# A change to a kernel

A Trainium2 kernel in raw Bass for eight cores. Each change is traced through the code before it is run; then its result is given, and at the end why.

## The inputs

From the reference program:

~~~python
kernel_name = 'mk_sandwich_d1_jaxref_1024_da24b4'
~~~

The reference program's inputs, by name, type and shape, before any split over the cores:

~~~text
L0_attn_input_sequence: float32 [16, 4096, 1024]
L0_attn_steps_raw: float32 [256]
L0_attn_G_raw: float32 [256]
L0_attn_A_raw: float32 [256]
L0_attn_B_mat: float32 [256, 1024, 2]
L0_attn_C_mat: float32 [1024, 256, 2]
L0_attn_D_vec: float32 [1024]
L0_ffn_w1: float32 [4096, 1024]
L0_ffn_b1: float32 [4096]
L0_ffn_w2: float32 [1024, 4096]
L0_ffn_b2: float32 [1024]
~~~

## The kernel

This version passes the check below. Parts that the changes do not touch are left out, as marked.

~~~python
import numpy as np
from contextlib import ExitStack
import concourse.bass as bass
import concourse.mybir as mybir
from concourse.bass_utils import run_bass_kernel_spmd
F32 = mybir.dt.float32
BF16 = mybir.dt.bfloat16
FP8 = mybir.dt.float8e4
AF = mybir.ActivationFunctionType
ALU = mybir.AluOpType
H = 1024
P = 256
HF = 4096
T = 512
EPS = 1e-5
NSLOT = 7
NEARLY = 24
SCRATCH = 1024
class Tally:
    def __init__(self):
        self.n = 0
        self.at = {}
        self.final = False
    def did(self, *name):
        self.n += 1
        if name:
            self.at[name] = self.n
        return self.n
    def __getitem__(self, name):
        if not isinstance(name, tuple):
            name = (name,)
        return self.at[name] if self.final else self.at.get(name, 0)
class Dry:
    def op(self, *args, **kwargs):
        return self
    wait_ge = then_inc = copy = matmul = transpose = activation = dma_start = op
    tensor_copy = tensor_tensor = tensor_scalar = tensor_relu = reciprocal = memset = op
    tensor_tensor_scan = scalar_tensor_tensor = bn_stats = bn_aggr = tensor_reduce = op
def build_program(nc: bass.Bass, L=4096, SEQS=2):
    NCH = L // T
    NU = NCH * SEQS
    d_x = nc.dram_tensor("x", [SEQS, L, H], F32, kind="ExternalInput").ap()
    d_steps = nc.dram_tensor("steps_raw", [P], F32, kind="ExternalInput").ap()
    d_G = nc.dram_tensor("G_raw", [P], F32, kind="ExternalInput").ap()
    d_A = nc.dram_tensor("A_raw", [P], F32, kind="ExternalInput").ap()
    d_B = nc.dram_tensor("B_mat", [P, H, 2], F32, kind="ExternalInput").ap()
    d_C = nc.dram_tensor("C_mat", [H, P, 2], F32, kind="ExternalInput").ap()
    d_D = nc.dram_tensor("D_vec", [H], F32, kind="ExternalInput").ap()
    d_w1 = nc.dram_tensor("w1", [HF, H], F32, kind="ExternalInput").ap()
    d_b1 = nc.dram_tensor("b1", [HF], F32, kind="ExternalInput").ap()
    d_w2 = nc.dram_tensor("w2", [H, HF], F32, kind="ExternalInput").ap()
    d_b2 = nc.dram_tensor("b2", [H], F32, kind="ExternalInput").ap()
    d_id = nc.dram_tensor("ident", [128, 128], F32, kind="ExternalInput").ap()
    d_out = nc.dram_tensor("out", [SEQS, L, H], F32, kind="ExternalOutput").ap()
    s_w1 = nc.dram_tensor("scr_w1", [8, 128, 8 * 512], FP8, kind="Internal").ap()
    es = ExitStack()
    with es:
        def sb(name, shape, dt):
            return es.enter_context(nc.sbuf_tensor(name, shape, dt))
        cB = sb("cB", [128, 8 * 512], BF16)
        cC = sb("cC", [128, 4 * H], BF16)
        gab = sb("gab", [128, 4 * T], F32)
        gG = sb("gG", [128, 4 * T], F32)
        drep = sb("drep", [128, H], BF16)
        b2rep = sb("b2rep", [128, H], F32)
        a2rep = sb("a2rep", [128, H], F32)
        b1col = sb("b1col", [128, 32], F32)
        a1col = sb("a1col", [128, 32], F32)
        a2acc = sb("a2acc", [128, 32], F32)
        a2col = sb("a2col", [128, 8], F32)
        id16 = sb("id16", [128, 128], BF16)
        id32 = sb("id32", [128, 128], F32)
        w1r = [sb(f"w1r{r}", [128, 8 * 512], FP8) for r in range(3)]
        w2r = sb("w2r", [128, 32 * H], FP8)
        gel = sb("gel", [128, 32 * T], BF16)
        XS = sb("xs", [128, NSLOT * H], F32)
        xl = [sb(f"xl{r}", [128, H], F32) for r in range(2)]
        pool = [sb(f"pool{r}", [128, H], F32) for r in range(3)]
        n1tm = sb("n1tm", [128, 4 * H], BF16)
        n1fm = sb("n1fm", [128, 8 * T], BF16)
        n2fm = sb("n2fm", [128, 8 * T], BF16)
        n2tm = [sb(f"n2tm{r}", [128, H], BF16) for r in range(2)]
        U = sb("u", [128, 4 * T], F32)
        ys = sb("ys", [128, 4 * T], BF16)
        raw = sb("raw", [128, 4 * 12], F32)
        mv = sb("mv", [128, 16 * 2], F32)
        te = sb("te", [128, 16], F32)
        rsn = sb("rsn", [128, 16 * 2], F32)
        mhalf = sb("mhalf", [128, 2], F32)
        half = sb("half", [128, 2], F32)
        wst = [sb(f"wst{r}", [128, H], F32) for r in range(3)]
        pv = sb("pv", [128, 48], F32)
        cAT = sb("cAT", [128, 4], F32)
        cST = sb("cST", [128, 4], F32)
        cBT = sb("cBT", [128, 4], F32)
        dlc = [sb(f"dlc{s}", [128, 4], F32) for s in range(SEQS)]
        dls = [sb(f"dls{s}", [128, 4], F32) for s in range(SEQS)]
        pce = sb("pce", [128, 4], F32)
        pse = sb("pse", [128, 4], F32)
        tt1 = sb("tt1", [128, 4], F32)
        tt2 = sb("tt2", [128, 4], F32)
        tt3 = sb("tt3", [128, 4], F32)
        tt4 = sb("tt4", [128, 4], F32)
        pb = [es.enter_context(nc.psum_tensor(f"pb{r}", [128, 512], F32)) for r in range(2)]
        pcm = [es.enter_context(nc.psum_tensor(f"pc{r}", [128, 1024], F32)) for r in range(2)]
        ptf = [es.enter_context(nc.psum_tensor(f"pt{r}", [128, 512], F32)) for r in range(2)]
        pt = [p.ap().bitcast(BF16) for p in ptf]
        def sem(name):
            return es.enter_context(nc.semaphore(name))
        pe_done = sem("pe_done")
        dve_done = sem("dve_done")
        act_done = sem("act_done")
        gp_done = sem("gp_done")
        d_par = sem("d_par")
        d_BC = [sem("d_B"), sem("d_C")]
        d_wst = [sem(f"d_wst{r}") for r in range(12)]
        d_w1w = [sem(f"d_w1w{r}") for r in range(3)]
        d_w1s = [sem(f"d_w1r{r}") for r in range(3)]
        d_xl = [sem(f"d_xl{r}") for r in range(2)]
        d_xs = [sem(f"d_xs{r}") for r in range(NSLOT)]
        d_st = [sem(f"d_st{r}") for r in range(NSLOT)]
        d_t1 = sem("d_t1")
        d_t3 = [sem(f"d_t3{r}") for r in range(2)]
        E_, V_, A_, G_ = Tally(), Tally(), Tally(), Tally()
        stageF = gel.ap().bitcast(F32)
        bcF = w2r.ap().bitcast(F32)
        slots8 = XS.ap().bitcast(FP8)
        BANK = {}
        def stage(j):
            if j < 32:
                return stageF[:, (j % 8) * H:(j % 8 + 1) * H]
            return wst[j % 4][:, :] if j % 4 < 3 else pool[2][:, :]
        def staged(j):
            return (d_wst[j % 8], 16 * (j // 8 + 1)) if j < 32 else (d_wst[8 + j % 4], 16 * ((j - 32) // 4 + 1))
        def turned(p):
            return slots8[:, (4 + p % 3) * 4 * H:(5 + p % 3) * 4 * H]
        def by_dve(j):
            return j >= 32 and j % 2 == 0
        def slot(u, m):
            k = (4 * u + m) % NSLOT
            return XS[:, k * H:(k + 1) * H]
        def dram_tile(d, u, m):
            c, s = u // SEQS, u % SEQS
            return d[s, c * T + m * 128:c * T + (m + 1) * 128, :]
        def bps(v, b):
            return pcm[b % 2][:, 0:512] if v == 1 else pb[b % 2][:, :]
        PIX = (0, 1, 0, 2)
        PV = {"steps_raw": 0, "G_raw": 2, "A_raw": 4}
        for k, nme in enumerate(("steps", "S", "r2", "r", "rinv", "alpha", "tau", "cth", "s2th",
                                 "w2cr", "fscale", "tmpa", "tmpb", "ns2", "ss2", "rc")):
            PV[nme] = 6 + 2 * k
        def pva(nme):
            return pv[:, PV[nme]:PV[nme] + 2]
        def pvh(nme, h):
            return pv[:, PV[nme] + h:PV[nme] + h + 1]
        def sp_program(e):
            def load_xl(v, i):
                k = 4 * v + i
                if k >= 6:
                    e.wait_ge(act_done, A_["ap", 1, (k - 2) // 4, (k - 2) % 4])
                e.dma_start(out=xl[k % 2][:, :], in_=dram_tile(d_x, v, i)).then_inc(d_xl[k % 2], 16)
            def load_xs(v, m):
                k = 4 * v + m
                if k >= NSLOT:
                    e.wait_ge(d_st[k % NSLOT], 16 * (k // NSLOT))
                elif k >= 4:
                    e.wait_ge(d_w1w[k - 4], 16 * len(range(k - 4, 8, 3)))
                e.dma_start(out=slot(v, m), in_=dram_tile(d_x, v, m)).then_inc(d_xs[k % NSLOT], 16)
            def store(u, m):
                k = (4 * u + m) % NSLOT
                e.wait_ge(dve_done, V_["out", u, m])
                e.dma_start(out=dram_tile(d_out, u, m), in_=slot(u, m)).then_inc(d_st[k], 16)
            def load_w(j):
                back = j - 8 if j < 32 else j - 4
                if j == 35:
                    e.wait_ge(dve_done, V_["x1", 0, 3])
                elif j >= 36 and by_dve(back):
                    e.wait_ge(dve_done, V_["wabs", back])
                elif 8 <= j < 32 or j >= 36:
                    e.wait_ge(act_done, A_["wabs", back])
                src = (d_w1[j * 128:(j + 1) * 128, :] if j < 32 else
                       d_w2[(j - 32) // 4 * 128:((j - 32) // 4 + 1) * 128, (j % 4) * 1024:(j % 4 + 1) * 1024])
                e.dma_start(out=stage(j), in_=src).then_inc(staged(j)[0], 16)
            def keep_w1(p):
                e.wait_ge(act_done, A_["wsgn", 4 * p + 3, 1])
                e.dma_start(out=s_w1[p, :, :], in_=turned(p)).then_inc(d_w1w[p % 3], 16)
            def load_w1(n):
                if n >= 8 * NU:
                    return
                if n >= 3:
                    e.wait_ge(pe_done, E_["f1", (n - 3) // 8, ((n - 3) % 8) * 4 + 3])
                if n < 8:
                    e.wait_ge(d_w1w[n % 3], 16 * (n // 3 + 1))
                e.dma_start(out=w1r[n % 3][:, :], in_=s_w1[n % 8, :, :]).then_inc(d_w1s[n % 3], 16)
            def turn1(w, i):
                e.wait_ge(act_done, A_["ap", 1, w, i])
                if i == 0:
                    e.wait_ge(pe_done, E_["bu", w - 1, 3])
                e.dma_start(out=n1fm.ap().rearrange("q (k j) -> q k j", k=8)[:, :, i * 128:(i + 1) * 128],
                            in_=n1tm[:, i * H:(i + 1) * H], transpose=True).then_inc(d_t1, 16)
            def turn3(v, m):
                e.wait_ge(act_done, A_["ap", 2, v, m])
                if m == 0:
                    e.wait_ge(pe_done, E_["f1", v - 1, 31])
                e.dma_start(out=n2fm.ap().rearrange("q (k j) -> q k j", k=8)[:, :, m * 128:(m + 1) * 128],
                            in_=n2tm[m % 2][:, :], transpose=True).then_inc(d_t3[m % 2], 16)
            e.dma_start(out=id32[:, :], in_=d_id).then_inc(d_par, 16)
            e.dma_start(out=pool[0][0:2, 0:128], in_=d_steps.rearrange("(h p) -> h p", p=128)).then_inc(d_par, 16)
            e.dma_start(out=pool[0][2:4, 0:128], in_=d_G.rearrange("(h p) -> h p", p=128)).then_inc(d_par, 16)
            e.dma_start(out=pool[0][4:6, 0:128], in_=d_A.rearrange("(h p) -> h p", p=128)).then_inc(d_par, 16)
            e.dma_start(out=pool[0][32:64, 0:128], in_=d_b1.rearrange("(a p) -> a p", p=128)).then_inc(d_par, 16)
            e.dma_start(out=pool[2][0:1, :], in_=d_D[None, :]).then_inc(d_par, 16)
            e.dma_start(out=XS[0:1, 6 * H:7 * H], in_=d_b2[None, :]).then_inc(d_par, 16)
            for m in range(4):
                load_xs(0, m)
            for h in range(2):
                e.dma_start(out=bcF[:, h * 2048:(h + 1) * 2048],
                            in_=d_B[h * 128:(h + 1) * 128, :, :].rearrange("p h t -> p (h t)")).then_inc(d_BC[0], 16)
            for j in range(8):
                load_w(j)
            e.dma_start(out=bcF[:, 4096:8192].rearrange("p (db qt) -> p db qt", db=8),
                        in_=d_C.rearrange("(db p) q t -> p db (q t)", p=128)).then_inc(d_BC[1], 16)
            for j in range(8, 32):
                load_w(j)
                if j % 4 == 3 and j >= 11:
                    keep_w1((j - 11) // 4)
                if j >= 27 and j < 30:
                    load_w1(j - 27)
            if NU > 1:
                load_xl(1, 0)
                load_xl(1, 1)
            for j in range(32, 64):
                if j == 35:
                    keep_w1(6)
                load_w(j)
                if j == 35:
                    keep_w1(7)
                if j in (36, 39, 44, 49, 54, 59):
                    load_w1((36, 39, 44, 49, 54, 59).index(j) + 3)
                if j == 35 and NU > 1:
                    load_xl(1, 2)
                if j == 36 and NU > 1:
                    load_xl(1, 3)
                if j in (37, 38, 42, 43) and NU > 1:
                    turn1(1, (37, 38, 42, 43).index(j))
                if j in (45, 46, 47) and NU > 1:
                    load_xs(1, j - 45)
            for n in (9, 10):
                load_w1(n)
            if NU > 2:
                load_xl(2, 0)
                load_xl(2, 1)
                load_xl(2, 2)
                load_xl(2, 3)
                turn1(2, 0)
                turn1(2, 1)
            if NU > 1:
                turn3(1, 0)
                turn3(1, 1)
            if NU > 2:
                turn1(2, 2)
                turn1(2, 3)
            if NU > 1:
                turn3(1, 2)
            store(0, 0)
            if NU > 1:
                load_xs(1, 3)
                turn3(1, 3)
            store(0, 1)
            for u in range(1, NU):
                v, w = u + 1, u + 2
                store(u - 1, 2)
                if v < NU:
                    load_xs(v, 0)
                store(u - 1, 3)
                load_w1(8 * u + 3)
                if w < NU:
                    load_xl(w, 0)
                    load_xl(w, 1)
                if v < NU:
                    load_xs(v, 1)
                load_w1(8 * u + 4)
                if v < NU:
                    load_xs(v, 2)
                for p in range(5, 8):
                    load_w1(8 * u + p)
                if w < NU:
                    load_xl(w, 2)
                    load_xl(w, 3)
                for p in range(8, 11):
                    load_w1(8 * u + p)
                if w < NU:
                    turn1(w, 0)
                    turn1(w, 1)
                if v < NU:
                    turn3(v, 0)
                    turn3(v, 1)
                if w < NU:
                    turn1(w, 2)
                    turn1(w, 3)
                if v < NU:
                    turn3(v, 2)
                store(u, 0)
                if v < NU:
                    load_xs(v, 3)
                    turn3(v, 3)
                store(u, 1)
            store(NU - 1, 2)
            store(NU - 1, 3)
            for k in range(NSLOT):
                e.wait_ge(d_st[k], 16 * len(range(k, 4 * NU, NSLOT)))
        def gp_program(e):
            def ln(L_, v, m):
                k = 4 * (L_ - 1) + m
                e.wait_ge(dve_done, V_["s", L_, v, m])
                if v >= 1:
                    e.wait_ge(act_done, A_["ap", L_, v - 1, m])
                e.tensor_scalar(te[:, k:k + 1], mv[:, 2 * k + 1:2 * k + 2], EPS, None,
                                ALU.add, ALU.bypass).then_inc(gp_done, 1)
                e.wait_ge(gp_done, G_.did())
                e.tensor_tensor(rsn[:, 2 * k:2 * k + 1], te[:, k:k + 1], mhalf[:, 0:1], ALU.pow).then_inc(gp_done, 1)
                e.wait_ge(gp_done, G_.did())
                e.tensor_scalar(rsn[:, 2 * k + 1:2 * k + 2], mv[:, 2 * k:2 * k + 1], rsn[:, 2 * k:2 * k + 1], -1.0,
                                ALU.mult, ALU.mult).then_inc(gp_done, 1)
                G_.did("ln", L_, v, m)
            e.memset(mhalf[:, :], -0.5).then_inc(gp_done, 1)
            G_.did()
            e.memset(half[:, :], 0.5).then_inc(gp_done, 1)
            e.wait_ge(gp_done, G_.did())
            e.wait_ge(dve_done, V_["r2"])
            e.tensor_tensor(pva("r"), pva("r2"), half[:, :], ALU.pow).then_inc(gp_done, 1)
            G_.did("r")
            e.tensor_tensor(pva("rinv"), pva("r2"), mhalf[:, :], ALU.pow).then_inc(gp_done, 1)
            G_.did("rinv")
            for m in range(4):
                ln(1, 0, m)
            ln(3, 0, 0)
            ln(3, 0, 1)
            ln(3, 0, 2)
            ln(2, 0, 0)
            ln(3, 0, 3)
            ln(2, 0, 1)
            ln(2, 0, 2)
            ln(2, 0, 3)
            if NU > 1:
                for i in range(4):
                    ln(1, 1, i)
                ln(3, 1, 0)
                ln(3, 1, 1)
                ln(2, 1, 0)
                ln(3, 1, 2)
                ln(3, 1, 3)
            if NU > 2:
                ln(1, 2, 0)
                ln(1, 2, 1)
            if NU > 1:
                ln(2, 1, 1)
                ln(2, 1, 2)
            ln(4, 0, 0)
            if NU > 2:
# ... lines 361 to 390 left out
        def pe_program(e):
            used = []
            wn = [0]
            def bank(*name):
                n = len(used)
                if n >= 2 and used[n - 2][0] == "w":
                    e.wait_ge(act_done, A_[("wsgn",) + used[n - 2][1:]])
                elif n >= 2 and used[n - 2][0] in ("cB", "cC") or n >= 2 and used[n - 2][:2] == ("t1", 0):
                    e.wait_ge(act_done, A_[("evac",) + used[n - 2]])
                elif n >= 2:
                    e.wait_ge(dve_done, V_[("evac",) + used[n - 2]])
                used.append(name)
                BANK[name] = n % 2
                return n % 2
            def eight(srcs, *name):
                b = bank(*name)
                for k in range(8):
                    tr = e.transpose(pt[b][:, k * 128:(k + 1) * 128], srcs[k], id16[:, :])
                tr.then_inc(pe_done, 1)
                E_.did(*name)
            def four(srcs, *name):
                b = bank(*name)
                for k in range(4):
                    tr = e.transpose(ptf[b][:, k * 128:(k + 1) * 128], srcs[k], id32[:, :])
                tr.then_inc(pe_done, 1)
                E_.did(*name)
            def pump(n):
                for j in range(wn[0], min(64, wn[0] + n)):
                    e.wait_ge(*staged(j))
                    s = stage(j)
                    for h in range(2):
                        four([s[:, (4 * h + k) * 128:(4 * h + k + 1) * 128] for k in range(4)], "w", j, h)
                wn[0] = min(64, wn[0] + n)
            def t1(v, i):
                e.wait_ge(act_done, A_["ap", 1, v, i])
                eight([n1tm[:, i * H + k * 128:i * H + (k + 1) * 128] for k in range(8)], "t1", v, i)
            def t3(v, m):
                e.wait_ge(act_done, A_["ap", 2, v, m])
                eight([n2tm[m % 2][:, k * 128:(k + 1) * 128] for k in range(8)], "t3", v, m)
            def b_group(v, b):
                if b == 0 and v == 0:
                    e.wait_ge(act_done, A_["evac", "t1", 0, 3])
                elif b == 0:
                    e.wait_ge(d_t1, 64 * v)
                if b >= 2:
                    e.wait_ge(dve_done, V_["u", v, b - 2])
                elif v == 1:
                    e.wait_ge(dve_done, V_["mix", 0, b + 2])
                elif v >= 2:
                    e.wait_ge(act_done, A_["gelu", v - 2, 30 + b])
                    if v == 2:
                        e.wait_ge(dve_done, V_["a2rep"])
                for k in range(8):
                    mm = e.matmul(bps(v, b), cB[:, k * 512 + b * 128:k * 512 + (b + 1) * 128],
                                  n1fm[:, k * T:(k + 1) * T], start=(k == 0), stop=(k == 7))
                mm.then_inc(pe_done, 1)
                E_.did("bu", v, b)
            def c_tile(v, m):
                if m == 0:
                    e.wait_ge(dve_done, V_["ys", v, 3])
                if m >= 2:
                    e.wait_ge(dve_done, V_["mix", v, m - 2])
                elif v >= 2:
                    e.wait_ge(dve_done, V_["evA", v - 2, 2 + m])
                elif v == 1:
                    e.wait_ge(dve_done, V_["u", 1, 2 + m])
                else:
                    e.wait_ge(act_done, A_["b2rep"])
                for kb in range(4):
                    for ng in range(2):
                        mm = e.matmul(pcm[m % 2][:, ng * 512:(ng + 1) * 512],
                                      ys[:, kb * T + m * 128:kb * T + (m + 1) * 128],
                                      cC[:, kb * H + ng * 512:kb * H + (ng + 1) * 512],
                                      start=(kb == 0), stop=(kb == 3))
                mm.then_inc(pe_done, 1)
                E_.did("c", v, m)
            def ffn1(u, hb):
                g = 8 * u + hb // 4
                hbq = hb % 4
                if hbq == 0:
                    e.wait_ge(d_w1s[g % 3], 16 * (g // 3 + 1))
                if hb >= 2:
                    e.wait_ge(act_done, A_["gelu", u, hb - 2])
                elif u == 0:
                    e.wait_ge(dve_done, V_["u", 0, 2 + hb])
                elif u + 1 < NU:
                    e.wait_ge(dve_done, V_["u", u + 1, 2 + hb])
                elif u >= 2:
                    e.wait_ge(act_done, A_["gelu", u - 1, 30 + hb])
                else:
                    e.wait_ge(dve_done, V_["a2rep"])
                if hb == 0 and u == 0:
                    e.wait_ge(dve_done, V_["evac", "t3", 0, 3])
                elif hb == 0:
                    e.wait_ge(d_t3[0], 32 * u)
                    e.wait_ge(d_t3[1], 32 * u)
                w = w1r[g % 3]
                for k in range(8):
                    mm = e.matmul(pb[hb % 2][:, :], w[:, k * 512 + hbq * 128:k * 512 + (hbq + 1) * 128],
                                  n2fm[:, k * T:(k + 1) * T], start=(k == 0), stop=(k == 7))
                mm.then_inc(pe_done, 1)
                E_.did("f1", u, hb)
            def ffn2(u, m, hb):
                if hb == 0:
                    if m == 0:
                        e.wait_ge(act_done, A_["gelu", u, 29])
                    if m >= 2:
                        e.wait_ge(dve_done, V_["evA", u, m - 2])
                    elif u + 1 < NU:
                        e.wait_ge(dve_done, V_["mix", u + 1, 2 + m])
                    elif u >= 1:
                        e.wait_ge(dve_done, V_["evA", u - 1, 2 + m])
                if m == 0 and hb >= 30:
                    e.wait_ge(act_done, A_["gelu", u, hb])
                for ng in range(2):
                    mm = e.matmul(pcm[m % 2][:, ng * 512:(ng + 1) * 512],
                                  gel[:, hb * T + m * 128:hb * T + (m + 1) * 128],
                                  w2r[:, hb * H + ng * 512:hb * H + (ng + 1) * 512],
                                  start=(hb == 0), stop=(hb == 31), skip_group_check=True)
                if hb == 31:
                    mm.then_inc(pe_done, 1)
                    E_.did("f2", u, m)
            e.wait_ge(d_par, 112)
            e.transpose(pcm[0][:, 0:6], pool[0][0:6, 0:128], id32[0:6, 0:6]).then_inc(pe_done, 1)
            E_.did("ptr")
            e.transpose(pcm[1][:, 0:32], pool[0][32:64, 0:128], id32[32:64, 32:64]).then_inc(pe_done, 1)
            E_.did("b1tr")
            e.wait_ge(dve_done, V_["drow"])
            e.wait_ge(dve_done, V_["b1col"])
            for ng in range(2):
                mm = e.matmul(pcm[1][:, ng * 512:(ng + 1) * 512], ys[0:1, 1024:1152], ys[0:1, ng * 512:(ng + 1) * 512],
                              start=True, stop=True)
            mm.then_inc(pe_done, 1)
            E_.did("drep")
            for ng in range(2):
                mm = e.matmul(pcm[0][:, ng * 512:(ng + 1) * 512], pool[0][0:1, 128:256],
                              XS[0:1, 6 * H + ng * 512:6 * H + (ng + 1) * 512], start=True, stop=True)
            mm.then_inc(pe_done, 1)
            E_.did("b2rep")
            bview = n2fm.ap().rearrange("q (pb h t) -> q pb h t", pb=2, t=2)
            cview = bcF[:, 4096:8192].rearrange("q (db pq t) -> q db pq t", db=8, t=2)
            def b_turn(t_, pbk):
                e.wait_ge(act_done, A_["b16", pbk])
                eight([bview[:, pbk, hb * 128:(hb + 1) * 128, t_] for hb in range(8)], "cB", t_ * 2 + pbk)
            t1(0, 0)
            t1(0, 1)
            b_turn(0, 0)
            b_turn(0, 1)
            t1(0, 2)
            t1(0, 3)
            b_turn(1, 0)
            b_turn(1, 1)
            for b in range(2):
                b_group(0, b)
            pump(8)
            e.wait_ge(d_BC[1], 16)
            for kphi in range(4):
                for h in range(2):
                    four([cview[:, 4 * h + db, (kphi % 2) * 128:(kphi % 2 + 1) * 128, kphi // 2] for db in range(4)],
                         "cC", kphi, h)
            pump(2)
            b_group(0, 2)
            pump(2)
            b_group(0, 3)
            pump(8)
            c_tile(0, 0)
            c_tile(0, 1)
            pump(1)
            c_tile(0, 2)
            pump(1)
            c_tile(0, 3)
            pump(1)
            t3(0, 0)
            t3(0, 1)
            pump(NEARLY - 23)
            t3(0, 2)
            t3(0, 3)
            for hb in range(32):
                ffn1(0, hb)
                pump(2 if hb % 4 == 0 else 1)
                if NU > 1:
                    if hb in (15, 16, 18, 20):
                        b_group(1, (15, 16, 18, 20).index(hb))
                    if hb in (27, 28, 30, 31):
                        c_tile(1, (27, 28, 30, 31).index(hb))
            for m in range(4):
                for hb in range(32):
                    ffn2(0, m, hb)
                    if m == 0 and hb == 20:
                        e.wait_ge(dve_done, V_["dia"])
                        e.wait_ge(act_done, A_["gelu", 0, 31])
                        for ng in range(2):
                            mm = e.matmul(pb[ng][:, :], wst[1][:, 0:128], wst[0][:, ng * 512:(ng + 1) * 512],
                                          start=True, stop=True)
                        mm.then_inc(pe_done, 1)
                        E_.did("a2rep")
                    if NU > 2:
                        if m == 2 and hb in (4, 16):
                            b_group(2, (4, 16).index(hb))
                        if m == 3 and hb in (0, 12):
                            b_group(2, 2 + (0, 12).index(hb))
            for u in range(1, NU):
                v, w = u + 1, u + 2
                for hb in range(32):
                    ffn1(u, hb)
                    if v < NU and hb in (8, 10, 16, 18):
                        c_tile(v, (8, 10, 16, 18).index(hb))
                for m in range(4):
                    for hb in range(32):
                        ffn2(u, m, hb)
                        if w < NU:
                            if m == 1 and hb in (8, 20):
                                b_group(w, (8, 20).index(hb))
                            if m == 2 and hb in (4, 16):
                                b_group(w, 2 + (4, 16).index(hb))
        def act_program(e):
            wn = [0]
            def pump(n):
                for j in range(wn[0], min(64, wn[0] + n)):
                    for h in range(2):
                        if j < 32:
                            p, hbq = j // 4, j % 4
                            if hbq == 0 and p >= 3 and h == 0:
                                e.wait_ge(d_w1w[p % 3], 16 * (p // 3))
                            elif j < 12 and hbq == 0 and h == 0:
                                e.wait_ge(pe_done, E_["b2rep"])
                            dst = turned(p).rearrange("q (k j) -> q k j", k=8)[:, 4 * h:4 * h + 4, hbq * 128:(hbq + 1) * 128]
                        else:
                            db, q = (j - 32) // 4, j % 4
                            if j == 32 and h == 0:
                                e.wait_ge(pe_done, E_["cC", 3, 1])
                            dst = w2r.ap().rearrange("q (b d) -> q b d", b=32)[:, q * 8 + 4 * h:q * 8 + 4 * h + 4,
                                                                             db * 128:(db + 1) * 128]
                        e.wait_ge(pe_done, E_["w", j, h])
                        e.activation(dst, ptf[BANK.get(("w", j, h), 0)][:, :].rearrange("q (k j) -> q k j", k=4), AF.Sign,
                                     saturate=False).then_inc(act_done, 1)
                        A_.did("wsgn", j, h)
                    if by_dve(j):
                        continue
                    if j < 32:
                        e.activation(stage(j), stage(j), AF.Abs, scale=1.0 / H,
                                     accum_out=a1col[:, j:j + 1]).then_inc(act_done, 1)
                    else:
                        e.activation(stage(j), stage(j), AF.Abs, accum_out=a2acc[:, j - 32:j - 31]).then_inc(act_done, 1)
                    A_.did("wabs", j)
                wn[0] = min(64, wn[0] + n)
            def t1_out(v, i):
                e.wait_ge(pe_done, E_["t1", v, i])
                e.copy(n1fm.ap().rearrange("q (k j) -> q k j", k=8)[:, :, i * 128:(i + 1) * 128],
                       pt[BANK.get(("t1", v, i), 0)].rearrange("q (k j) -> q k j", k=8)).then_inc(act_done, 1)
                A_.did("evac", "t1", v, i)
            def b_out(k):
                e.wait_ge(pe_done, E_["cB", k])
                e.copy(cB.ap().rearrange("q (k j) -> q k j", k=8)[:, :, k * 128:(k + 1) * 128],
                       pt[BANK.get(("cB", k), 0)].rearrange("q (k j) -> q k j", k=8)).then_inc(act_done, 1)
                A_.did("evac", "cB", k)
            def c_out(k, h):
                e.wait_ge(pe_done, E_["cC", k, h])
                e.activation(cC[:, k * H + h * 512:k * H + (h + 1) * 512], ptf[BANK.get(("cC", k, h), 0)][:, :], AF.Identity,
                             scale=-1.0 if k >= 2 else 1.0).then_inc(act_done, 1)
                A_.did("evac", "cC", k, h)
            def b_scale(h):
                e.wait_ge(dve_done, V_["fscale"])
                e.wait_ge(d_BC[0], 32)
                e.activation(n2fm[:, h * 2048:(h + 1) * 2048], bcF[:, h * 2048:(h + 1) * 2048], AF.Identity,
                             scale=pvh("fscale", h)).then_inc(act_done, 1)
                A_.did("b16", h)
            def apply(L_, v, m, dst, src):
                k = 4 * (L_ - 1) + m
                e.wait_ge(gp_done, G_["ln", L_, v, m])
                e.activation(dst, src, AF.Identity, scale=rsn[:, 2 * k:2 * k + 1],
                             bias=rsn[:, 2 * k + 1:2 * k + 2]).then_inc(act_done, 1)
                A_.did("ap", L_, v, m)
            def n1(v, i):
                if v >= 1:
                    e.wait_ge(dve_done, V_["mix", v - 1, i])
                apply(1, v, i, n1tm[:, i * H:(i + 1) * H], slot(0, i) if v == 0 else xl[(4 * v + i) % 2][:, :])
            def n2(v, m):
                if m >= 2 and v >= 1:
                    e.wait_ge(d_t3[m % 2], 32 * v - 16)
                elif v >= 2:
                    e.wait_ge(d_t3[m % 2], 32 * (v - 1))
                elif m >= 2:
                    e.wait_ge(pe_done, E_["t3", 0, m - 2])
                elif v == 1:
                    e.wait_ge(pe_done, E_["t3", 0, m + 2])
                apply(2, v, m, n2tm[m % 2][:, :], slot(v, m))
            def mixed(v, m):
                apply(3, v, m, pool[PIX[m]][:, :], pool[PIX[m]][:, :])
            def last(u, m):
                apply(4, u, m, pool[m % 2][:, :], pool[m % 2][:, :])
            def gelu(u, hb):
                e.wait_ge(pe_done, E_["f1", u, hb])
                if u == 0:
                    e.wait_ge(act_done, A_["wabs", 24 + hb // 4])
                e.activation(gel[:, hb * T:(hb + 1) * T], pb[hb % 2][:, :], AF.Gelu, bias=b1col[:, hb:hb + 1],
                             scale=a1col[:, hb:hb + 1]).then_inc(act_done, 1)
                A_.did("gelu", u, hb)
            e.wait_ge(dve_done, V_["pv"])
            e.activation(pva("steps"), pva("steps_raw"), AF.Sigmoid).then_inc(act_done, 1)
            A_.did("sig")
            e.wait_ge(pe_done, E_["drep"])
            e.copy(drep[:, :], pcm[1][:, :]).then_inc(act_done, 1)
            A_.did("drep")
            e.wait_ge(dve_done, V_["tanhin"])
            e.activation(pva("alpha"), pva("tmpb"), AF.Tanh, scale=1.0 / 1.99).then_inc(act_done, 1)
            A_.did("tanh")
            e.wait_ge(pe_done, E_["b2rep"])
            e.copy(b2rep[:, :], pcm[0][:, :]).then_inc(act_done, 1)
            A_.did("b2rep")
            n1(0, 0)
            n1(0, 1)
            b_scale(0)
            t1_out(0, 0)
            t1_out(0, 1)
            b_scale(1)
            n1(0, 2)
            n1(0, 3)
            b_out(0)
            b_out(1)
            t1_out(0, 2)
            t1_out(0, 3)
            b_out(2)
            b_out(3)
            pump(8)
            for k in range(4):
                for h in range(2):
                    c_out(k, h)
            pump(12)
            mixed(0, 0)
            pump(1)
            mixed(0, 1)
            pump(1)
            mixed(0, 2)
            n2(0, 0)
            pump(1)
            mixed(0, 3)
            n2(0, 1)
            pump(NEARLY - 23)
            n2(0, 2)
            n2(0, 3)
            for hb in range(32):
                if hb == 0:
                    pump(2)
                gelu(0, hb)
                if hb:
                    pump(2 if hb % 4 == 0 else 1)
                if NU > 1:
                    if hb in (5, 6, 10, 11):
                        n1(1, (5, 6, 10, 11).index(hb))
                    if hb == 29:
                        mixed(1, 0)
                    if hb == 31:
                        mixed(1, 1)
            if NU > 1:
                mixed(1, 2)
                mixed(1, 3)
            if NU > 2:
                n1(2, 0)
                n1(2, 1)
            if NU > 1:
                n2(1, 0)
                n2(1, 1)
            last(0, 0)
            if NU > 2:
                n1(2, 2)
                n1(2, 3)
            if NU > 1:
                n2(1, 2)
            last(0, 1)
            if NU > 1:
                n2(1, 3)
            last(0, 2)
            for u in range(1, NU):
                v, w = u + 1, u + 2
                for hb in range(32):
                    gelu(u, hb)
                    if hb == 3:
                        last(u - 1, 3)
                    if v < NU:
                        if hb == 13:
                            mixed(v, 0)
                        if hb == 15:
                            mixed(v, 1)
                        if hb == 22:
                            mixed(v, 2)
                        if hb == 24:
                            mixed(v, 3)
                    if w < NU:
                        if hb == 17:
                            n1(w, 0)
                        if hb == 19:
                            n1(w, 1)
                        if hb == 28:
                            n1(w, 2)
                        if hb == 30:
                            n1(w, 3)
                if v < NU:
                    n2(v, 0)
                    n2(v, 1)
                last(u, 0)
                if v < NU:
                    n2(v, 2)
                last(u, 1)
                if v < NU:
                    n2(v, 3)
                last(u, 2)
            last(NU - 1, 3)
        def dve_program(e):
            sn = [0]
            M, A, S = ALU.mult, ALU.add, ALU.subtract
            def after(mark):
                e.wait_ge(dve_done, mark)
            def tt(out, in0, in1, op, *name):
                if V_.n:
                    e.wait_ge(dve_done, V_.n)
                e.tensor_tensor(out, in0, in1, op).then_inc(dve_done, 1)
                return V_.did(*name)
            def ts(out, in0, s1, s2, op0, op1, *name):
                if V_.n:
                    e.wait_ge(dve_done, V_.n)
                e.tensor_scalar(out, in0, s1, s2, op0, op1).then_inc(dve_done, 1)
                return V_.did(*name)
            def cp(out, in_, *name):
                if V_.n:
                    e.wait_ge(dve_done, V_.n)
                e.tensor_copy(out, in_).then_inc(dve_done, 1)
                return V_.did(*name)
            def rc(out, in_, *name):
                e.wait_ge(dve_done, V_.n)
                e.reciprocal(out, in_).then_inc(dve_done, 1)
                return V_.did(*name)
            def ms(ap, val, *name):
                if V_.n:
                    e.wait_ge(dve_done, V_.n)
                e.memset(ap, val).then_inc(dve_done, 1)
                return V_.did(*name)
            def mul(out, a, b, *name):
                return tt(pva(out), pva(a), pva(b), M, *name)
            def evac(dst, *name):
                e.wait_ge(pe_done, E_[name])
                e.tensor_copy(dst, pt[BANK.get(name, 0)].rearrange("q (k j) -> q k j", k=8)).then_inc(dve_done, 1)
                V_.did("evac", *name)
            def wabs(*js):
                for j in js:
                    e.wait_ge(pe_done, E_["w", j, 1])
                    e.tensor_reduce(a2acc[:, j - 32:j - 31], stage(j), mybir.AxisListType.X, A,
                                    apply_absolute_value=True).then_inc(dve_done, 1)
                    V_.did("wabs", j)
            def stats(L_, v, m, src):
                k = 4 * (L_ - 1) + m
                n = sn[0]
                r0 = 12 * (n % 4)
                if n >= 4:
                    e.wait_ge(dve_done, V_["raw", n - 4])
                e.bn_stats(raw[:, r0:r0 + 6], src[:, 0:512]).then_inc(dve_done, 1)
                V_.did()
                e.bn_stats(raw[:, r0 + 6:r0 + 12], src[:, 512:1024]).then_inc(dve_done, 1)
                e.wait_ge(dve_done, V_.did())
                if v >= 1:
                    e.wait_ge(gp_done, G_["ln", L_, v - 1, m])
                e.bn_aggr(mv[:, 2 * k:2 * k + 2], raw[:, r0:r0 + 12]).then_inc(dve_done, 1)
# ... lines 853 to 855 left out
            def stats1(v, i):
                k = 4 * v + i
                if v == 0:
                    e.wait_ge(d_xs[k], 16)
                    stats(1, v, i, slot(0, i))
                else:
                    e.wait_ge(d_xl[k % 2], 16 * (k // 2 - 1))
                    stats(1, v, i, xl[k % 2])
            def n2fm_in(v, m):
                evac(n2fm.ap().rearrange("q (k j) -> q k j", k=8)[:, :, m * 128:(m + 1) * 128], "t3", v, m)
            def dterm(v, i):
                if v == 0:
                    e.wait_ge(pe_done, E_["t1", 0, i])
                elif i == 0:
                    e.wait_ge(d_t1, 64 * v)
                e.tensor_tensor(n1tm[:, i * H:(i + 1) * H], drep[:, :], n1tm[:, i * H:(i + 1) * H], M).then_inc(dve_done, 1)
                V_.did("dt", v, i)
            def u1(b):
                return U[:, (b % 2) * T:(b % 2 + 1) * T]
            def u2(b):
                return U[:, (2 + b % 2) * T:(3 + b % 2) * T]
            def umul(v, b):
                e.wait_ge(pe_done, E_["bu", v, b])
                if b >= 2 or v >= 1:
                    after(V_["ys", v if b >= 2 else v - 1, (b + 2) % 4])
                hp = b % 2
                e.tensor_tensor(u1(b), bps(v, b), gab[:, hp * T:(hp + 1) * T], M).then_inc(dve_done, 1)
                V_.did("u1", v, b)
                e.tensor_tensor(u2(b), bps(v, b), gab[:, (2 + hp) * T:(3 + hp) * T], M).then_inc(dve_done, 1)
                V_.did("u", v, b)
            def tail(v, b):
# ... lines 887 to 904 left out
                after(V_.did())
                if b == 0 and v >= 1:
                    e.wait_ge(pe_done, E_["c", v - 1, 3])
                e.tensor_tensor(ys[:, b * T:(b + 1) * T], u1(b), u2(b), A).then_inc(dve_done, 1)
                V_.did("ys", v, b)
            def carry(v):
                s = v % SEQS
                tt(tt1[:, :], cAT[:, :], pce[:, :], M)
                tt(tt2[:, :], cST[:, :], pse[:, :], M)
                tt(tt3[:, :], cAT[:, :], pse[:, :], M)
                tt(tt4[:, :], cBT[:, :], pce[:, :], M)
                tt(dlc[s][:, :], tt1[:, :], tt2[:, :], A)
                tt(dls[s][:, :], tt3[:, :], tt4[:, :], S)
            def mix(v, m):
                q = pool[PIX[m]]
                e.wait_ge(pe_done, E_["c", v, m])
                after(V_["dt", v, m])
                if v == 1 and m == 3:
                    e.wait_ge(act_done, A_["wabs", 63])
                if m == 2:
                    after(V_["x1", v, 0])
                elif v >= 2 and m < 2:
                    after(V_["out", v - 2, 2 + m])
                elif v >= 1:
# ... lines 929 to 932 left out
            def x1(v, m):
                k = 4 * v + m
                e.wait_ge(d_xs[k % NSLOT], 16 * (k // NSLOT + 1))
                e.wait_ge(act_done, A_["ap", 3, v, m])
                e.tensor_tensor(slot(v, m), slot(v, m), pool[PIX[m]][:, :], A).then_inc(dve_done, 1)
                after(V_.did("x1", v, m))
                stats(2, v, m, slot(v, m))
# ... lines 940 to 953 left out
            def out(u, m):
                e.wait_ge(act_done, A_["ap", 4, u, m])
                if u + 1 < NU:
                    e.wait_ge(act_done, A_["ap", 2, u, m])
                e.tensor_tensor(slot(u, m), slot(u, m), pool[m % 2][:, :], A).then_inc(dve_done, 1)
                V_.did("out", u, m)
# ... lines 960 to 1277 left out
~~~

## The check

Each version is built for the chip and then run in the instruction-level simulator with its race detector on. The run must end, and the outputs must be finite and agree with the reference within bounds. A version can fail by a data race, a semaphore race, a deadlock, NaN or inf, wrong values, a read of memory that it has not written, or a refusal by the build. The simulator fills memory that was never written with NaN and refuses most reads of bytes that still belong to an earlier tile.

## Change 1, to the kernel above

~~~diff
--- before.py
+++ after.py
@@ -14,7 +14,6 @@
 T = 512
 EPS = 1e-5
 NSLOT = 7
-NEARLY = 24
 SCRATCH = 1024
 class Tally:
     def __init__(self):
@@ -559,15 +558,17 @@
             c_tile(0, 2)
             pump(1)
             c_tile(0, 3)
-            pump(1)
+            pump(2)
             t3(0, 0)
+            pump(3)
             t3(0, 1)
-            pump(NEARLY - 23)
+            pump(3)
             t3(0, 2)
+            pump(2)
             t3(0, 3)
             for hb in range(32):
                 ffn1(0, hb)
-                pump(2 if hb % 4 == 0 else 1)
+                pump(1)
                 if NU > 1:
                     if hb in (15, 16, 18, 20):
                         b_group(1, (15, 16, 18, 20).index(hb))
@@ -720,21 +721,19 @@
             mixed(0, 0)
             pump(1)
             mixed(0, 1)
-            pump(1)
+            pump(3)
             mixed(0, 2)
             n2(0, 0)
-            pump(1)
+            pump(2)
             mixed(0, 3)
             n2(0, 1)
-            pump(NEARLY - 23)
+            pump(3)
             n2(0, 2)
+            pump(3)
             n2(0, 3)
             for hb in range(32):
-                if hb == 0:
-                    pump(2)
                 gelu(0, hb)
-                if hb:
-                    pump(2 if hb % 4 == 0 else 1)
+                pump(1)
                 if NU > 1:
                     if hb in (5, 6, 10, 11):
                         n1(1, (5, 6, 10, 11).index(hb))
~~~

### Trace

1. The diff by hunk.
- `NEARLY = 24` goes; every printed use of it goes too.
- PE before FFN1: `pump(1)` after `c_tile(0, 3)` becomes `pump(2)`. `pump(3)`, `pump(3)` and `pump(2)` now stand between the four `t3(0, m)`. They use the two `ptf` banks, the staging buffers and `pe_done`.
- PE FFN1 loop: `pump(1)` for every `hb`.
- ACT before the gelus: after `mixed(0, 0)` the pumps are 1, 3, 2, 3, 3. They touch `turned(p)` (slots 4 to 6 of `XS`), `stage(j)`, `a1col` and `act_done`.
- ACT gelu loop: `gelu(0, hb)` and then `pump(1)`. The `pump(2)` before the first gelu goes.

2. Totals. PE before: 8+2+2+8 = 20, then 21, 22, 23, 24, then 40 in the loop (eight 2s and twenty-four 1s), 64 in all. PE after: 20, 21, 22, 24, 27, 30, 32, then 32 in the loop, 64. ACT after: 20, 21, 24, 26, 29, 32, then 32, 64. Both engines cover every j, in ascending order, so the totals agree.

3. Does the new mix of `t3` and `w` on the two transpose banks close a cycle? `bank()` waits for the reader of the bank's use two back.
- PE: w23, t3(0,0), w24, w25, w26, t3(0,1), w27 to w29, t3(0,2), w30, w31, t3(0,3).
- w(24,0) waits for `wsgn` (23,1), which ACT has in its `pump(3)` before `mixed(0, 2)`. w(24,1) waits for `V_["evac", "t3", 0, 0]`.
- t3(0,1) waits for `ap` (2,0,1) and `wsgn` (26,0). ACT issues n2(0,1) and then w26, and PE has turned w26 by then.
- t3(0,2) needs n2(0,2) and `wsgn` (29,0). ACT does w26 to w28, n2(0,2), w29, and PE turns w27 to w29 before t3(0,2).
- t3(0,3) needs n2(0,3), which ACT issues after w31, and PE has w31 before it.
One point stays open: ACT's w24 comes before `mixed(0, 3)`, and w(24,1) depends on the DVE evacuation of t3(0,0). The calls that order `n2fm_in(0, 0)` against `x1(0, 3)` are in left-out lines, so nothing is concluded from it.

4. Is the sign buffer `turned(p)` still protected? For p = 6 ACT waits `d_w1w[0]` >= 32, which is keep_w1(0) and keep_w1(3). SP issues keep_w1(3) at j = 23. For p = 7 it waits `d_w1w[1]` >= 32, with keep_w1(4) at j = 27. The waits are inside `pump`, so they moved with the pumps. `load_xs(1, 0)` still waits for 48 on `d_w1w[0]`.

5. Does `gelu` overwrite staging that is still read? `gel` shares bytes with stages 0 to 7, and `gelu(0, hb)` waits for `A_["wabs", 24 + hb // 4]`. All of w24 to w31 now come before gelu 0, and each `wabs` follows a wait on PE's (j,1). That order holds more strongly than before.

6. The second half of the weights is loaded by SP, so the loop needs a trace against SP's queue. For j >= 32 SP runs in this order:
- j = 32, 33, 34: `load_w` with no wait, into `wst[0]`, `wst[1]`, `wst[2]`.
- j = 35: `keep_w1(6)` (wsgn (27,1)), `load_w(35)` (V x1 (0,3)), `keep_w1(7)` (wsgn (31,1)), then `load_xl(1, 2)`.
- j = 36: `load_w(36)` (V wabs 32), `load_w1(3)`, `load_xl(1, 3)`.
- j = 37: `load_w(37)`, `turn1(1, 0)`.
keep_w1(7) needs only w31, which now precedes the gelu loop.

7. What does `load_xl(1, 2)` wait for? k = 4·1+2 = 6, so `if k >= 6:` is taken, and the line is `e.wait_ge(act_done, A_["ap", 1, (k - 2) // 4, (k - 2) % 4])`, that is `ap` (1,1,0). This is the read of `xl[0]` by `n1(1, 0)`. The dispatch `if j == 35 and NU > 1` applies: NU = 8·2 = 16. SP's later commands, `load_w(36)` included, stand behind this wait in its instruction stream.

8. When does ACT reach `n1(1, 0)`? It is the first of `hb in (5, 6, 10, 11)`, after the pump of trip 5.
- Before the change: 24 + 2 at hb = 0, 27, 28, 29 at hb = 1 to 3, 31 at hb = 4, 32 at hb = 5. The last weight pumped is w31, loaded long before SP's j = 35.
- After the change: 32 at entry, w32 at hb = 0, w33, w34, w35 at hb = 1 to 3, w36 at hb = 4, w37 at hb = 5, and only then `n1(1, 0)`.
So ACT now needs w36 and w37 before `n1(1, 0)`.

9. Can w36 arrive without it? PE's `pump(1)` at hb = 4 runs `e.wait_ge(*staged(36))`: j-32 = 4, so the semaphore is `d_wst[8]` and the value 16·(4//4+1) = 32. The load of w32 gives 16; only `load_w(36)` gives the other 16. No other printed transfer increments it. The cycle is then:
- SP: `load_xl(1, 2)` waits for `ap` (1,1,0), and `load_w(36)` is behind it.
- PE: at hb = 4 waits for `d_wst[8]` >= 32.
- ACT: after `gelu(0, 4)` waits for `E_["w", 36, 0]`, and `n1(1, 0)` is behind it.
Can a stale or lower count let a wait through? The values are recorded in the Tally per name: `ap` (1,1,0) is a point later in ACT's own count than the w36 signs, and `act_done` is raised by ACT only. No.

10. Do the left-out lines matter to this cycle? SP, PE and ACT code is printed for these trips, and DVE work cannot raise `act_done`, `pe_done` or `d_wst[8]` in place of the three waits. An earlier stall in step 3's open point would also be a hang.

11. Remaining places. `load_w1(3)` to `load_w1(8)` wait on FFN1 groups already behind the corresponding pumps, and `turn1(1, 0)` at j = 37 would match trip 5; neither is reached. No new operand or engine form appears, so build legality is unaffected.

12. Weighing. The bank, sign-buffer and gelu-overlay questions close on their waits. The cycle SP to ACT to PE over w36 holds on every schedule, and only an equivalent hang could come sooner. The forecast is that the kernel stops in FFN1 of unit 0, near hb = 4, with no engine able to move on.

Verdict before the run: it deadlocks (chance of passing: 3 in 100).

### Result

The version deadlocked.

~~~text
DeadlockException: Deadlock detected!
simulate(): machine quiescent with 5 timeline(s) still parked — deadlock:
  Core 0: PE waits for DVE, DVE waits for ACT, ACT waits for PE.
  Core 0: PE is stuck at I-526 (EventSemaphore, just before kernel.py:413): dve_done (Sem101) is 199 and must be >= 210. DVE I-11465 (TensorTensor, kernel.py:936) would add 1, but comes 1 instruction after I-11464, where DVE is stuck; 1777 more instructions would add to it.
  Core 0: DVE is stuck at I-11464 (EventSemaphore, just before kernel.py:936): act_done (Sem102) is 103 and must be >= 109. ACT I-15723 (Activation, kernel.py:626) would add 1, but comes 1 instruction after I-15722, where ACT is stuck; 862 more instructions would add to it.
  Core 0: ACT is stuck at I-15722 (EventSemaphore, just before kernel.py:626): pe_done (Sem100) is 78 and must be >= 79. PE I-530 (Matmult, kernel.py:413) would add 1, but comes 4 instructions after I-526, where PE is stuck; 778 more instructions would add to it.
  Core 0: PL is stuck at I-18707 (EventSemaphore, just before kernel.py:317): dve_done (Sem101) is 199 and must be >= 203. DVE I-11465 (TensorTensor, kernel.py:936) would add 1, but comes 1 instruction after I-11464, where DVE is stuck; 1777 more instructions would add to it.
  Core 0: SP is stuck at I-17675 (EventSemaphore, just before kernel.py:185): act_done (Sem102) is 103 and must be >= 115. ACT I-15723 (Activation, kernel.py:626) would add 1, but comes 1 instruction after I-15722, where ACT is stuck; 862 more instructions would add to it.
~~~

## Trying a fix

PE needs `dve_done` 210 and stands before w(24,1), `pe_done` 79. Its bank was last used by `t3(0, 0)`, so 210 is that evacuation. DVE is in `x1(0, 3)` and needs `act_done` 109, which is `mixed(0, 3)`: 103 is `wsgn` (24,0), w24 ends at 105, w25 at 108. ACT waits for 79. The new `pump(2)` before `mixed(0, 3)` closes the cycle that step 3 left open. ACT must issue `mixed(0, 3)` and `n2(0, 1)` first, as before the change. Behind it lies the cycle of steps 6 to 9: `n1(1, 0)` must precede w36, and `n1(1, 1)` must precede w37 for `load_xl(1, 3)`. The `b_group(1, b)` calls also slid from w43, w45, w47, w50 to w47, w48, w50, w52; DVE's left-out order likely depends on that, so they return to those weights.

~~~diff
--- before.py
+++ after.py
@@ -571,6 +571,6 @@
                 pump(1)
                 if NU > 1:
-                    if hb in (15, 16, 18, 20):
-                        b_group(1, (15, 16, 18, 20).index(hb))
+                    if hb in (11, 13, 15, 18):
+                        b_group(1, (11, 13, 15, 18).index(hb))
                     if hb in (27, 28, 30, 31):
                         c_tile(1, (27, 28, 30, 31).index(hb))
@@ -725,8 +725,7 @@
             mixed(0, 2)
             n2(0, 0)
-            pump(2)
             mixed(0, 3)
             n2(0, 1)
-            pump(3)
+            pump(5)
             n2(0, 2)
             pump(3)
@@ -736,6 +735,6 @@
                 pump(1)
                 if NU > 1:
-                    if hb in (5, 6, 10, 11):
-                        n1(1, (5, 6, 10, 11).index(hb))
+                    if hb in (3, 4, 10, 11):
+                        n1(1, (3, 4, 10, 11).index(hb))
                     if hb == 29:
                         mixed(1, 0)
~~~

DVE can finish `x1(0, 3)` and evacuate `t3(0, 0)` before ACT needs w(24,1). ACT still pumps 20+1+3+5+3 = 32 weights before the gelus. `n1(1, 0)` follows w35 and `n1(1, 1)` follows w36, both already loaded; the later `turn1` waits fit their trips. `b_group(1, 0)` after w43 meets its fourth transpose, since ACT reaches `n1(1, 3)` in that trip. The remaining risk is the left-out DVE order of `wabs` and the unit 1 calls. Chance of passing: 84 in 100.

The patched version passed the check.

The run confirms the patch as a whole; the patched version was not run on a chip. Moving `mixed(0, 3)` ahead of w24 and the first two `n1` calls ahead of w36 and w37 cures both cycles. By the printed queues the second could be mended in SP instead, with `load_xl(1, 2)` after `load_w(37)` and `load_xl(1, 3)` after `load_w(38)`. That was not run, and `load_w(38)` waits for DVE's `wabs` of w34, whose place against `stats1(1, 3)` is in left-out lines. The `b_group` hunk guesses at left-out DVE lines and is not proven needed. Given up is w24 and w25 ahead of `mixed(0, 3)`.

## Why change 1 failed

The rule comes from the code: each engine runs its own queue, so a wait holds everything that stands behind it, and `bank()` ties a transpose to the reader of its bank's use two back. The work that this reader, or anything queued ahead of it on its engine, still needs must not stand behind that transpose. Here the reader, the evacuation of `t3(0, 0)`, stands behind `x1(0, 3)` on DVE, and `x1(0, 3)` needs `mixed(0, 3)`. In the passing kernel ACT needed only w22 before `mixed(0, 3)`, and PE turned w22 before `t3(0, 0)`.

The second fault breaks the same rule on SP. A wait in `load_xl(1, 2)` or `load_xl(1, 3)` holds every later `load_w`, so the `n1` call that it waits for must not stand behind one of those weights on ACT. Before the change `n1(1, 0)` came after w31 and `n1(1, 1)` after w32, which were loaded ahead of both waits.

The architecture page of the Trainium skill describes independent instruction streams that synchronize through semaphores, so a chip would hang too.

The trace in hindsight. The outcome was right, but by a wrong first cause: step 9's cycle was never reached. Step 3 found the real edge, w(24,1) on the evacuation of t3(0,0), and left it open because the DVE order was omitted; the result settles it.

Step 9, "No other printed transfer increments it": eight loads, every fourth j from 32 to 60, raise `d_wst[8]`; those from 40 on stand behind `load_w(36)`, so the step's conclusion holds.

Step 12, "The bank, sign-buffer and gelu-overlay questions close on their waits": step 3 left the bank question open. "stops in FFN1 of unit 0, near hb = 4": PE stopped at w(24,1), before `t3(0, 1)`.

The SP cycle of steps 6 to 9 follows from the code as a second fault, not run alone. The patched version lacks it: `n1(1, 0)` moves to hb = 3, after w35, and `n1(1, 1)` to hb = 4, after w36.

To carry over. When work is moved earlier between engines that share two alternating PSUM banks, trace each bank's use two back to its reader, list what that reader and the work queued ahead of it on its engine wait for, and check that none of it stands behind work that needs the new transpose.
